# A change to a kernel

A Trainium2 kernel in Tile for eight cores. Each change is traced through the code before it is run; then its result is given, and at the end why.

## The reference

~~~python
import numpy as np
import jax
import jax.numpy as jnp
def _softmax(x, axis=-1):
    return jax.nn.softmax(x, axis=axis)
def _gelu(x):
    return jax.nn.gelu(x, approximate=True)
def _silu(x):
    return jax.nn.silu(x)
def _sigmoid(x):
    return jax.nn.sigmoid(x)
def _layernorm(x, axis=-1, eps=1e-05):
    m = jnp.mean(x, axis=axis, keepdims=True)
    v = jnp.var(x, axis=axis, keepdims=True)
    return (x - m) / jnp.sqrt(v + eps)
def _scatter_add(tgt, idx, src, axis=0):
    return tgt.at[idx].add(src)
def _segment_sum(src, seg, n):
    return jax.ops.segment_sum(src, seg, n)
kernel_name = 'mk_prb_d1_jaxref_r8_14e9fd'
def setup_float32(seed: int=0):
    np.random.seed(seed)
    _w = jnp.asarray
    def _L0_attn_setup():
        import jax, jax.numpy as jnp
        import numpy as np
        B, T = (4, 256)
        D_MODEL = 128
        N_HEADS = 8
        HEAD_DIM = 32
        KV_LRANK = 64
        def _orthogonalize_per_head(w):
            chunks = w.reshape(N_HEADS, HEAD_DIM, D_MODEL)
            def ns(m):
                A = m @ m.T
                Bm = 1.5 * jnp.eye(HEAD_DIM, dtype=m.dtype) - 0.5 * A
                return Bm @ m
            return jax.vmap(ns)(chunks).reshape(w.shape)
        key = jax.random.key(0)
        ks = jax.random.split(key, 6)
        def lin(k, out_dim, in_dim):
            bound = 1.0 / np.sqrt(in_dim)
            return jax.random.uniform(k, (out_dim, in_dim), jnp.float32, -bound, bound)
        Wq = _orthogonalize_per_head(lin(ks[0], N_HEADS * HEAD_DIM, D_MODEL))
        return {'x': jax.random.normal(ks[1], (B, T, D_MODEL), jnp.float32), 'Wq': Wq, 'Wkv_down': lin(ks[2], KV_LRANK, D_MODEL), 'Wk_up': lin(ks[3], N_HEADS * HEAD_DIM, KV_LRANK), 'Wv_up': lin(ks[4], N_HEADS * HEAD_DIM, KV_LRANK), 'Wo': lin(ks[5], D_MODEL, N_HEADS * HEAD_DIM)}
    _L0_attn_in = _L0_attn_setup()
    def _L0_ffn_setup():
        import jax, jax.numpy as jnp
        import numpy as np
        TOP_K = 2
        key = jax.random.key(0)
        ks = jax.random.split(key, 5)
        B, T, D, F, E = (2, 256, 128, 512, 8)
        x = jax.random.normal(ks[0], (B, T, D), dtype=jnp.float32)
        router_w = jax.random.normal(ks[1], (D, E + 1), dtype=jnp.float32) * 0.02
        router_b = jax.random.normal(ks[2], (E + 1,), dtype=jnp.float32) * 0.02
        w1 = jax.random.normal(ks[3], (E, D, F), dtype=jnp.float32) * 0.02
        w2 = jax.random.normal(ks[4], (E, F, D), dtype=jnp.float32) * 0.02
        return {'x': x, 'router_w': router_w, 'router_b': router_b, 'w1': w1, 'w2': w2}
    _L0_ffn_in = _L0_ffn_setup()
    _d = {'L0_attn_x': _L0_attn_in['x'], 'L0_attn_Wq': _L0_attn_in['Wq'], 'L0_attn_Wkv_down': _L0_attn_in['Wkv_down'], 'L0_attn_Wk_up': _L0_attn_in['Wk_up'], 'L0_attn_Wv_up': _L0_attn_in['Wv_up'], 'L0_attn_Wo': _L0_attn_in['Wo'], 'L0_ffn_router_w': _L0_ffn_in['router_w'], 'L0_ffn_router_b': _L0_ffn_in['router_b'], 'L0_ffn_w1': _L0_ffn_in['w1'], 'L0_ffn_w2': _L0_ffn_in['w2']}
    _x0 = _d['L0_attn_x']
    _d['L0_attn_x'] = jax.random.normal(jax.random.fold_in(jax.random.key(0), 1), (4, 1024, 128), dtype=_x0.dtype)
    del _x0
    return _d
def reference_float32(L0_attn_x, L0_attn_Wq, L0_attn_Wkv_down, L0_attn_Wk_up, L0_attn_Wv_up, L0_attn_Wo, L0_ffn_router_w, L0_ffn_router_b, L0_ffn_w1, L0_ffn_w2):
    def _L0_attn_ref(x, Wq, Wkv_down, Wk_up, Wv_up, Wo):
        import jax, jax.numpy as jnp
        import numpy as np
        B, T = (4, 256)
        D_MODEL = 128
        N_HEADS = 8
        HEAD_DIM = 32
        KV_LRANK = 64
        def _orthogonalize_per_head(w):
            chunks = w.reshape(N_HEADS, HEAD_DIM, D_MODEL)
            def ns(m):
                A = m @ m.T
                Bm = 1.5 * jnp.eye(HEAD_DIM, dtype=m.dtype) - 0.5 * A
                return Bm @ m
            return jax.vmap(ns)(chunks).reshape(w.shape)
        b, t, _ = x.shape
        q = (x @ Wq.T).reshape(b, t, N_HEADS, HEAD_DIM)
        kv_latent = x @ Wkv_down.T
        k = (kv_latent @ Wk_up.T).reshape(b, t, N_HEADS, HEAD_DIM)
        v = (kv_latent @ Wv_up.T).reshape(b, t, N_HEADS, HEAD_DIM)
        scale = HEAD_DIM ** (-0.5)
        scores = jnp.einsum('bqhd,bkhd->bhqk', q, k) * scale
        attn = jax.nn.softmax(scores, axis=-1)
        out = jnp.einsum('bhqk,bkhd->bqhd', attn, v)
        out = out.reshape(b, t, N_HEADS * HEAD_DIM)
        return out @ Wo.T
    def _L0_ffn_ref(x, router_w, router_b, w1, w2):
        import jax, jax.numpy as jnp
        import numpy as np
        TOP_K = 2
        E = w1.shape[0]
        logits = x @ router_w + router_b
        probs = jax.nn.softmax(logits, axis=-1)
        top_v, top_i = jax.lax.top_k(probs, TOP_K)
        gates = jnp.sum(jax.nn.one_hot(top_i, E + 1, dtype=x.dtype) * top_v[..., None], axis=-2)
        h = jax.nn.gelu(jnp.einsum('btd,edf->ebtf', x, w1), approximate=False)
        y = jnp.einsum('ebtf,efd->ebtd', h, w2)
        out = jnp.einsum('bte,ebtd->btd', gates[..., :E], y) + gates[..., E:] * x
        return out
    x = L0_attn_x
    xn = _layernorm(x, axis=-1)
    x = x + _L0_attn_ref(xn, L0_attn_Wq, L0_attn_Wkv_down, L0_attn_Wk_up, L0_attn_Wv_up, L0_attn_Wo) + _L0_ffn_ref(xn, L0_ffn_router_w, L0_ffn_router_b, L0_ffn_w1, L0_ffn_w2)
    return x
_drawn_inputs = setup_float32
def setup_float32(seed=0):
    import zlib
    import numpy as np
    out = dict(_drawn_inputs(seed))
    spreads = {}
    factors = {'L0_attn_Wq': 7.567,
     'L0_attn_Wkv_down': 7.632,
     'L0_attn_Wk_up': 7.562,
     'L0_attn_Wv_up': 6.046,
     'L0_attn_Wo': 6.062,
     'L0_ffn_router_b': 36.296,
     'L0_ffn_w1': 45.68,
     'L0_ffn_w2': 41.517,
     'L0_ffn_router_w': 8.0}
    for name, (base, spread) in spreads.items():
        noise = np.random.default_rng([zlib.crc32(name.encode()), seed]).standard_normal(out[name].shape)
        drawn = base * np.exp(spread * noise) if base else spread * noise
        out[name] = jnp.asarray(drawn.astype(out[name].dtype))
    for name, factor in factors.items():
        out[name] = (out[name] * factor).astype(out[name].dtype)
    return out
def setup_inputs():
    return {k: jnp.asarray(v).astype(jnp.bfloat16) for k, v in setup_float32(0).items()}
def reference(**inputs):
    out = reference_float32(**{k: v.astype(jnp.float32) for k, v in inputs.items()})
    return jax.tree.map(lambda v: v.astype(jnp.bfloat16), out)
~~~

## The kernel

This version passes the check below.

~~~python
from contextlib import ExitStack
import heapq
from concourse import mybir
import concourse.bass as bass
from concourse.kernels.custom_comms.operand import get_peer_info
from concourse.libnrt import PhysicalAddress
from concourse.masks import make_identity
from concourse.replica_groups import logical_to_physical_core_id
dt = mybir.dt
AF = mybir.ActivationFunctionType
ALU = mybir.AluOpType
AX = mybir.AxisListType
F32, BF, FH = dt.float32, dt.bfloat16, dt.float16
SCALE = 32 ** -0.5
ENGINES = {mybir.EngineType.PE, mybir.EngineType.Activation, mybir.EngineType.DVE, mybir.EngineType.Pool}
EULER = 2.718281828459045
def input_shard_spec():
    return {"L0_attn_x": (("core_a", "core_b"), "hbm", None)}
class Hold:
    def __init__(self, tag):
        self.tag, self.slot, self.want = tag, None, None
class Task:
    def __init__(self, **kw):
        self.__dict__.update(kw)
        self.end = None
class Sched:
    CROSS, SAME, SWITCH, URGENT, STARVE, BIAS = 0.2, 0.06, 0.105, 0.0, 0.3, 0.8
    def __init__(self, slots):
        self.free = {tag: [0.0] * n for tag, n in slots.items()}
        self.tasks = []
    def hold(self, tag):
        return Hold(tag)
    def add(self, eng, dur, fn, deps=(), prio=50, take=None, give=None, mode=0, after=0.0, feeds=None, half=None, self_arg=False):
        t = Task(eng=eng, dur=dur, fn=fn, deps=list(deps), prio=prio, take=take, give=give, mode=mode,
                 after=after, idx=len(self.tasks), feeds=feeds, half=half, sink=None, self_arg=self_arg)
        for d in t.deps:
            if d.feeds == eng and d.sink is None:
                d.sink = t
        self.tasks.append(t)
        return t
    def slot(self, t, now):
        ok = [i for i, x in enumerate(self.free[t.take.tag]) if x is not None and x <= now and t.take.want in (None, i)]
        return min(ok, key=lambda i: self.free[t.take.tag][i]) if ok else None
    def pick_pe(self, ready, mode, backlog, now):
        crit = [t for t in ready if t.prio < 10 and t.feeds is None]
        if crit:
            return crit[0]
        fill = [t for t in ready if t.feeds is None]
        best = {}
        for t in ready:
            if t.feeds is None or t.feeds in best:
                continue
            if t.half is not None and not (
                    mode == 1 or self.open_half == 1 - t.half or backlog["DVE"] < self.STARVE
                    or sum(x is not None and x <= now for x in self.free[t.take.tag]) > 1):
                continue
            best[t.feeds] = t
        slack = {}
        for f, t in best.items():
            slack[f] = backlog[f] - t.dur - (self.SWITCH if t.mode != mode else 0) - self.CROSS - (self.BIAS if f == "DVE" else 0)
        urgent = [f for f in best if slack[f] < self.URGENT]
        if urgent:
            return best[min(urgent, key=lambda f: slack[f])]
        same = [best[f] for f in ("DVE", "ACT") if f in best and best[f].mode == mode]
        if same:
            return same[0]
        same = [t for t in fill if t.mode == mode]
        if same:
            return same[0]
        if fill:
            return fill[0]
        for f in ("DVE", "ACT"):
            if f in best:
                return best[f]
        return None
    def run(self):
        todo = {}
        for t in self.tasks:
            todo.setdefault(t.eng, []).append(t)
        for q in todo.values():
            q.sort(key=lambda t: (t.prio, t.idx))
        idle = {e: 0.0 for e in todo}
        mode = 0
        now = 0.0
        left = len(self.tasks)
        fed = {"DVE": [], "ACT": []}
        self.open_half = None
        times = sorted({t.after for t in self.tasks})
        while left:
            for e, q in todo.items():
                if idle[e] > now:
                    continue
                ready = []
                for t in q:
                    if t.after > now or any(
                            d.end is None or d.end + (self.SAME if d.eng == e else self.CROSS) > now for d in t.deps):
                        continue
                    if t.take is not None and self.slot(t, now) is None:
                        continue
                    ready.append(t)
                    if e != "PE":
                        break
                if not ready:
                    continue
                t = ready[0]
                if e == "PE":
                    backlog = {}
                    for f in fed:
                        fed[f] = [x for x in fed[f] if x.end is None]
                        backlog[f] = max(0.0, idle[f] - now) + sum(x.dur for x in fed[f])
                    t = self.pick_pe(ready, mode, backlog, now)
                    if t is None:
                        continue
                if t.take is not None:
                    t.take.slot = self.slot(t, now)
                    self.free[t.take.tag][t.take.slot] = None
                dur = t.dur
                if e == "PE":
                    t.lead = 0 if self.open_half is None else 1 - self.open_half
                    if t.mode != 1 or t.mode != mode:
                        self.open_half, t.lead = None, 0
                    if t.half is not None:
                        if self.open_half == 1 - t.half:
                            dur, self.open_half = 0.02, None
                        else:
                            self.open_half = t.half
                    if t.mode != mode:
                        dur += self.SWITCH
                    mode = t.mode
                    if t.sink is not None:
                        fed[t.feeds].append(t.sink)
                t.end = now + dur
                idle[e] = t.end
                for x in (0.0, self.SAME, self.CROSS - 0.05, self.CROSS):
                    heapq.heappush(times, t.end + x)
                if t.give is not None:
                    self.free[t.give.tag][t.give.slot] = t.end + self.CROSS - 0.05
                t.fn(t) if t.self_arg else t.fn()
                q.remove(t)
                left -= 1
            while times and times[0] <= now + 1e-9:
                heapq.heappop(times)
            now = heapq.heappop(times) + 1e-9
def kernel(tc, ins, outs):
    nc = tc.nc
    out = outs[0]
    x = ins["L0_attn_x"]
    PE, ACT, DVE, POOL, SP = nc.tensor, nc.scalar, nc.vector, nc.gpsimd, nc.sync
    with ExitStack() as late, \
         tc.tile_pool(name="sb", bufs=1) as sb, \
         tc.tile_pool(name="pp", bufs=20) as pp, \
         tc.tile_pool(name="ps", bufs=1, space=bass.MemoryType.PSUM) as ps:
        slots = {"S": [ps.tile([128, 512], F32, name=f"S{i}") for i in range(3)],
                 "E": [ps.tile([128, 1024], F32, name=f"E{i}") for i in range(2)]}
        slots["S"].append(ps.tile([128, 512], F32, name="S3"))
        acc = slots["S"][3][:].rearrange("p (n d) -> p n d", n=4)
        def view(tag, i, dtype, width, rows=128):
            n = width // 2 if dtype in (BF, FH) else width
            ap = slots[tag][i][0:rows, 0:n]
            return ap.bitcast(dtype) if dtype in (BF, FH) else ap
        ACT.preload_act_table_set("natural_log_exp_and_others")
        x_own = sb.tile([128, 4, 128], BF, name="x_own")
        SP.dma_start(out=x_own[:], in_=x[0].rearrange("(p n) d -> p n d", p=128))
        x_peer = sb.tile([128, 4, 128], BF, name="x_peer")
        x_all = [x_own[:, n, :] for n in range(4)] + [x_peer[:, n, :] for n in range(4)]
        wku_r = sb.tile([128, 2, 64], BF, name="wku_r")
        SP.dma_start(out=wku_r[:], in_=ins["L0_attn_Wk_up"].rearrange("(j p) d -> p j d", p=128))
        wvu_r = sb.tile([128, 2, 64], BF, name="wvu_r")
        ACT.dma_start(out=wvu_r[:], in_=ins["L0_attn_Wv_up"].rearrange("(j p) d -> p j d", p=128))
        wkd = sb.tile([64, 128], BF, name="wkd")
        ACT.dma_start(out=wkd[:], in_=ins["L0_attn_Wkv_down"][:, :])
        wq_r = sb.tile([128, 2, 128], BF, name="wq_r")
        ACT.dma_start(out=wq_r[:], in_=ins["L0_attn_Wq"].rearrange("(j p) d -> p j d", p=128))
        rw = sb.tile([128, 9], BF, name="rw")
        SP.dma_start(out=rw[:], in_=ins["L0_ffn_router_w"][:, :])
        rb = sb.tile([1, 9], BF, name="rb")
        SP.dma_start(out=rb[:], in_=ins["L0_ffn_router_b"].rearrange("(a e) -> a e", a=1))
        w1 = sb.tile([128, 8, 512], BF, name="w1")
        w1v = ins["L0_ffn_w1"].rearrange("e d f -> d e f")
        for e in range(0, 8, 2):
            SP.dma_start(out=w1[:, e:e + 2, :], in_=w1v[:, e:e + 2])
        wo_r = sb.tile([128, 256], BF, name="wo_r")
        SP.dma_start(out=wo_r[:], in_=ins["L0_attn_Wo"][:, :])
        w2 = sb.tile([128, 8, 4, 128], BF, name="w2")
        w2v = ins["L0_ffn_w2"].rearrange("e (p c) d -> p e c d", c=4)
        SP.dma_start(out=w2[:, 0:4], in_=w2v[:, 0:4])
        SP.dma_start(out=w2[:, 4:8], in_=w2v[:, 4:8])
        with tc.manual_schedule(engines=ENGINES):
            wz = sb.tile([128, 512], BF, name="wz")
            DVE.memset(wz[:], 0.0)
            idb = sb.tile([128, 128], BF, name="idb")
            make_identity(nc, idb[:])
            epsb = sb.tile([128, 1], F32, name="epsb")
            DVE.memset(epsb[:], 1e-5)
            ones = sb.tile([128, 128], BF, name="ones")
            POOL.memset(ones[:], 1.0)
            wqT = sb.tile([128, 2, 128], FH, name="wqT")
            wkT = sb.tile([128, 2, 128], FH, name="wkT")
            idh = sb.tile([128, 128], FH, name="idh")
            POOL.tensor_copy(idh[:], idb[:])
            mask = sb.tile([128, 2], F32, name="mask")
            POOL.memset(mask[:], 0.0)
            kb = sb.tile([128, 2], F32, name="kb")
            POOL.memset(kb[:], 0.0)
            for r in range(4):
                POOL.memset(mask[32 * r:32 * r + 32, r % 2:r % 2 + 1], 1.0)
                POOL.memset(kb[32 * r:32 * r + 1, 1 - r % 2:2 - r % 2], 1.0)
            iot = sb.tile([128, 9], F32, name="iot")
            POOL.iota(iot[:], [[1, 9]], base=0, channel_multiplier=0, allow_small_or_imprecise_dtypes=True)
            mhalf = sb.tile([128, 4], F32, name="mhalf")
            POOL.memset(mhalf[:], -0.5)
            v = sb.tile([128, 8, 8, 33], FH, name="v")
            POOL.memset(v[:, :, :, 32:33], 1.0)
            nm = sb.tile([128, 4, 4, 128], FH, name="nm")
        every = [sb.tile([128, 8, 256], BF, name=f"every{k}") for k in range(2)]
        cc = late.enter_context(tc.collective(replica_groups=[list(range(8))], shared_outs=[x_peer[:], every[0][:], every[1][:]], sems=4))
        for arm in tc.SwitchCoreId([mybir.EngineType.Pool], n=128):
            first = arm.logical - arm.logical % 8
            there = PhysicalAddress.from_phys(logical_to_physical_core_id(first + (arm.logical % 8 ^ 1), arm.node_id_4))
            to, back = get_peer_info(arm.pa, there), get_peer_info(there, arm.pa)
            cc.remote_dma(x_peer[:].rearrange("p n d -> p (n d)"), x_own[:].rearrange("p n d -> p (n d)"), remote_sem=cc.sems[3],
                          pid=to.peer_pid, routing_id=to.peer_routing_id, dma_engine_mask=to.peer_dma_mask)
            cc.wait_inc(cc.sems[3], bin(back.peer_dma_mask).count("1"), acquire=[x_peer[:]])
        with tc.manual_schedule(engines=ENGINES):
            tw = slots["E"][1]
            def warm(k):
                for _ in range(k):
                    PE.matmul(tw[:, 0:512], wz[:, 0:128], wz[:], start=True, stop=True)
            st = sb.tile([128, 8, 6], F32, name="st")
            mv = sb.tile([128, 8, 2], F32, name="mv")
            rstd = sb.tile([128, 8], F32, name="rstd")
            lv = sb.tile([128, 8], F32, name="lv")
            nmr = sb.tile([128, 8], F32, name="nmr")
            xn = sb.tile([128, 8, 128], FH, name="xn")
            xnT = sb.tile([128, 1024], FH, name="xnT")
            xq = xnT[:, 0:512]
            def stats(g):
                for n in range(4 * g, 4 * g + 4):
                    DVE.bn_stats(st[:, n, :], x_all[n])
            def aggr(g):
                for n in range(4 * g, 4 * g + 4):
                    DVE.bn_aggr(mv[:, n, :], st[:, n, :])
            def root(g):
                s_ = slice(4 * g, 4 * g + 4)
                ACT.activation(lv[:, s_], mv[:, s_, 1], AF.Ln, bias=epsb[:])
                ACT.activation(rstd[:, s_], lv[:, s_], AF.Exp, scale=-0.5)
            def xn_dve(n):
                DVE.tensor_scalar(xn[:, n, :], x_all[n], mv[:, n, 0:1], rstd[:, n:n + 1], ALU.subtract, ALU.mult)
            def xn_act(n):
                ACT.activation(xn[:, n, :], x_all[n], AF.Identity, bias=nmr[:, n:n + 1], scale=rstd[:, n:n + 1])
            def mknmr(g):
                s_ = slice(4 * g, 4 * g + 4)
                DVE.scalar_tensor_tensor(nmr[:, s_], mv[:, s_, 0], -1.0, rstd[:, s_], ALU.mult, ALU.mult)
            warm(5)
            stats(0)
            aggr(0)
            t4 = view("S", 1, BF, 512)
            for n in range(2):
                PE.transpose(t4[:, n * 128:(n + 1) * 128], x_all[n], idb[:])
            t1 = view("S", 0, BF, 512, 64)
            for j in range(2):
                PE.transpose(t1[:, j * 128:(j + 1) * 128], wku_r[:, j, :], idb[:])
                PE.transpose(t1[:, 256 + j * 128:256 + (j + 1) * 128], wvu_r[:, j, :], idb[:])
            for n in range(2, 4):
                PE.transpose(t4[:, n * 128:(n + 1) * 128], x_all[n], idb[:])
            warm(1)
            xrT = sb.tile([128, 512], BF, name="xrT")
            wkvT = sb.tile([64, 512], BF, name="wkvT")
            DVE.tensor_copy(wkvT[:], t1)
            root(0)
            ACT.preload_act_table(AF.Gelu)
            t2 = view("S", 2, F32, 512)
            PE.matmul(t2, wkd[:], wkvT[:], start=True, stop=True)
            t0 = view("E", 0, BF, 256)
            t3 = [view("S", 3, FH, 256), view("E", 1, FH, 256)]
            wvT = sb.tile([128, 256], FH, name="wvT")
            lg = sb.tile([128, 6, 9], F32, name="lg")
            for n in range(3):
                xn_dve(n)
            POOL.tensor_scalar(xn[:, 3, :], x_all[3], mv[:, 3, 0:1], rstd[:, 3:4], ALU.subtract, ALU.mult)
            def t3_tp(k):
                for n in range(2 * k, 2 * k + 2):
                    PE.transpose(t3[k][:, n % 2 * 128:(n % 2 + 1) * 128], xn[:, n, :], idh[:])
            t3_tp(0)
            for j in range(2):
                PE.transpose(t0[:, j * 128:(j + 1) * 128], wq_r[:, j, :], idb[:])
            t3_tp(1)
            ACT.copy(wkT[:].rearrange("d g w -> d (g w)"), t2[:, 0:256])
            DVE.tensor_copy(xrT[:], t4)
            for k in range(2):
                DVE.tensor_copy(xnT[:, k * 256:(k + 1) * 256], t3[k])
            ACT.activation(wqT[:].rearrange("d g w -> d (g w)"), t0, AF.Copy, scale=SCALE)
            t5 = view("S", 0, F32, 96).rearrange("p (a b) -> p a b", a=6)
            for n in range(4):
                PE.matmul(t5[:, n, 0:9], xrT[:, n * 128:(n + 1) * 128], rw[:], start=True, stop=True)
            PE.matmul(t5[:, 4, 0:9], ones[:], rw[:], start=True, stop=True)
            PE.matmul(t5[:, 5, 0:9], ones[0:1, :], rb[:], start=True, stop=True)
            DVE.tensor_copy(lg[:], t5[:, :, 0:9])
            ACT.copy(wvT[:], t2[:, 256:512])
            sched = Sched({"S": 4, "E": 2})
            acc_hold = sched.hold("S")
            acc_hold.want = 3
            add = sched.add
            b49 = [128, 4, 9]
            lo, l1, l2, l3, u, ex, g1, g2, g, th_, den, num = [
                sb.tile(b49, F32, name=q) for q in ("lo", "l1", "l2", "l3", "u", "ex", "g1", "g2", "g", "th_", "den", "num")]
            m8 = sb.tile([128, 4, 8], F32, name="m8")
            i8 = sb.tile([128, 4, 8], dt.uint32, name="i8")
            i8f = sb.tile([128, 4, 2], F32, name="i8f")
            zs = sb.tile([128, 4], F32, name="zs")
            gb = sb.tile([128, 4, 8], BF, name="gb")
            gT = sb.tile([8, 512], BF, name="gT")
            G = sb.tile([128, 8, 512], BF, name="G")
            hT = sb.tile([128, 8, 4, 512], BF, name="hT")
            mx = sb.tile([128, 4, 2, 4, 2], F32, name="mx")
            woT = sb.tile([128, 2, 128], FH, name="woT")
            qall = sb.tile([128, 4, 512], FH, name="qall")
            qT = [qall[:, p, :] for p in range(4)]
            qA = [sb.tile([128, 512], FH, name=f"qA{p}") for p in range(4)]
            kT = [sb.tile([128, 1024], FH, name=f"kT{p}") for p in range(4)]
            gdram = nc.dram_tensor("gdram", [8, 512], BF)
            def f():
                POOL.tensor_tensor(l1[:], lg[:, 4:5, :].to_broadcast(b49), mv[:, 0:4, 0:1].to_broadcast(b49), ALU.mult)
                POOL.tensor_tensor(l2[:], lg[:, 0:4, :], l1[:], ALU.subtract)
                POOL.tensor_tensor(l3[:], l2[:], rstd[:, 0:4].unsqueeze(2).to_broadcast(b49), ALU.mult)
                POOL.tensor_tensor(lo[:], l3[:], lg[:, 5:6, :].to_broadcast(b49), ALU.add)
            r_lo = add("Pool", 0.8, f, prio=0)
            def f():
                for n in range(4):
                    DVE.max(m8[:, n, :], lo[:, n, :])
            r_mx = add("DVE", 0.31, f, [r_lo], prio=1)
            r_u = add("Pool", 0.3, lambda: POOL.tensor_tensor(u[:], lo[:], m8[:, :, 0:1].to_broadcast(b49), ALU.subtract), [r_mx], prio=0)
            r_th = add("ACT", 0.2, lambda: ACT.activation(th_[:], u[:], AF.Tanh, scale=0.5), [r_u], prio=0)
            def f():
                POOL.tensor_scalar(den[:], th_[:], -1.0, 1.0, ALU.mult, ALU.add)
                POOL.tensor_scalar(num[:], th_[:], 1.0, None, ALU.add)
            r_dn = add("Pool", 0.5, f, [r_th], prio=0)
            r_rc = add("DVE", 0.3, lambda: DVE.reciprocal(den[:], den[:]), [r_dn], prio=1)
            r_ex = add("Pool", 0.3, lambda: POOL.tensor_tensor(ex[:], num[:], den[:], ALU.mult), [r_rc], prio=0)
            def f():
                for n in range(4):
                    DVE.max_index(i8[:, n, :], m8[:, n, :], lo[:, n, :])
                DVE.tensor_copy(i8f[:], i8[:, :, 0:2])
            r_mi = add("DVE", 0.4, f, [r_mx], prio=2)
            def f():
                ib = iot[:].unsqueeze(1).to_broadcast(b49)
                DVE.tensor_tensor(g1[:], ib, i8f[:, :, 0:1].to_broadcast(b49), ALU.is_equal)
                DVE.tensor_tensor(g2[:], ib, i8f[:, :, 1:2].to_broadcast(b49), ALU.is_equal)
            r_eq = add("DVE", 0.22, f, [r_mi], prio=2)
            def f():
                DVE.tensor_reduce(zs[:], ex[:], AX.X, ALU.add)
                DVE.reciprocal(zs[:], zs[:])
            r_zs = add("DVE", 0.26, f, [r_ex], prio=1)
            def f():
                POOL.tensor_tensor(g1[:], g1[:], g2[:], ALU.add)
                POOL.tensor_tensor(g1[:], ex[:], g1[:], ALU.mult)
                POOL.tensor_tensor(g[:], g1[:], zs[:].unsqueeze(2).to_broadcast(b49), ALU.mult)
                POOL.tensor_copy(gb[:], g[:, :, 0:8])
            r_g = add("Pool", 1.1, f, [r_eq, r_zs], prio=0)
            nmset = add("Pool", 1.75, lambda: POOL.memset(nm[:], 0.0), [r_g], prio=3)
            h = sched.hold("S")
            def f(h=h):
                for n in range(4):
                    PE.transpose(view("S", h.slot, BF, 512, 8)[:, n * 128:(n + 1) * 128], gb[:, n, :], idb[:])
            r_gt = add("PE", 0.3, f, [r_g], prio=1, take=h)
            def f(h=h):
                DVE.tensor_copy(gT[:], view("S", h.slot, BF, 512, 8))
                SP.dma_start(out=gdram[:, :], in_=gT[:])
                for e in range(0, 8, 2):
                    SP.dma_start(out=G[:, e:e + 2, :], in_=gdram[e:e + 2, :].flatten().rearrange("(a n) -> a n", a=1).to_broadcast([128, 1024]).rearrange("p (e t) -> p e t", e=2))
            r_gv = add("DVE", 0.33, f, [r_gt], prio=1, give=h)
            Gd = [add(f"DMA{i}", 4.4 + 0.8 * i, lambda: None, [r_gv]) for i in range(4)]
            def f():
                for n in range(4, 8):
                    DVE.bn_stats(st[:, n, :], x_all[n])
            o_st = add("DVE", 0.82, f, prio=4)
            o_ag = add("DVE", 0.3, lambda: aggr(1), [o_st], prio=4)
            def f():
                POOL.tensor_scalar(lv[:, 4:8], mv[:, 4:8, 1], 1e-5, None, ALU.add)
                POOL.tensor_tensor(rstd[:, 4:8], lv[:, 4:8], mhalf[:], ALU.pow)
            o_rs = add("Pool", 1.3, f, [o_ag], prio=1)
            o_xn = [add("DVE", 0.23, lambda n=n: xn_dve(n), [o_rs], prio=5) for n in range(4, 8)]
            h = sched.hold("S")
            def f(h=h):
                for n in range(4):
                    PE.transpose(view("S", h.slot, FH, 512)[:, n * 128:(n + 1) * 128], xn[:, 4 + n, :], idh[:])
            o_tp = add("PE", 0.3, f, o_xn, prio=2, take=h)
            o_xT = add("DVE", 0.33, lambda h=h: DVE.tensor_copy(xnT[:, 512:1024], view("S", h.slot, FH, 512)), [o_tp], prio=3, give=h)
            def mm_k(out, p, c):
                PE.matmul(out, wkT[:, p, :], xnT[:, c * 512:(c + 1) * 512], start=True, stop=True)
            def mm_q(out, p):
                PE.matmul(out, wqT[:, p, :], xq, start=True, stop=True)
            def k_out(p, sl, src):
                ACT.activation(kT[p][:, sl], src, AF.Identity, bias=kb[:, p % 2:p % 2 + 1], scale=mask[:, p % 2:p % 2 + 1])
            def proj_v(gr, deps, prio):
                h = sched.hold("E")
                def f():
                    for n in range(4):
                        PE.matmul(slots["E"][h.slot][:, n * 256:(n + 1) * 256], xnT[:, (4 * gr + n) * 128:(4 * gr + n + 1) * 128], wvT[:], start=True, stop=True)
                a = add("PE", 0.526, f, deps, prio=prio, take=h, feeds="ACT")
                return add("ACT", 0.91, lambda: ACT.copy(v[:, 4 * gr:4 * gr + 4, :, 0:32], slots["E"][h.slot][:].rearrange("k (n h w) -> k n h w", n=4, w=32)),
                           [a], prio=prio, give=h)
            q_ok, k_ok = {}, {}
            h = sched.hold("S")
            a = add("PE", 0.263, lambda h=h: mm_k(view("S", h.slot, F32, 512), 0, 0), [], prio=0, take=h)
            k_ok[0, 0] = add("ACT", 0.66, lambda h=h: k_out(0, slice(0, 512), view("S", h.slot, F32, 512)), [a], prio=0)
            k10 = add("ACT", 0.66, lambda h=h: k_out(1, slice(0, 512), view("S", h.slot, F32, 512)), [k_ok[0, 0]], prio=4, give=h)
            h = sched.hold("S")
            a = add("PE", 0.263, lambda h=h: mm_q(view("S", h.slot, F32, 512), 0), [], prio=1, take=h)
            q_ok[0] = add("DVE", 0.6, lambda h=h: DVE.tensor_scalar(qT[0], view("S", h.slot, F32, 512), mask[:, 0:1], None, ALU.mult), [a], prio=0)
            q_ok[1] = add("DVE", 0.6, lambda h=h: DVE.tensor_scalar(qT[1], view("S", h.slot, F32, 512), mask[:, 1:2], None, ALU.mult), [q_ok[0]], prio=4, give=h)
            LANE = 100.0
            h = sched.hold("E")
            a = add("PE", 0.263, lambda h=h: mm_k(slots["E"][h.slot][:, 0:512], 0, 1), [o_xT], prio=3, take=h, feeds="ACT")
            k_ok[0, 1] = add("ACT", 0.66, lambda h=h: k_out(0, slice(512, 1024), slots["E"][h.slot][:, 0:512]), [a], prio=3)
            k_ok[1, 0] = k_ok[1, 1] = add("ACT", 0.66, lambda h=h: k_out(1, slice(512, 1024), slots["E"][h.slot][:, 0:512]), [k_ok[0, 1], k10], prio=4, give=h)
            h = sched.hold("E")
            a = add("PE", 0.263, lambda h=h: mm_q(slots["E"][h.slot][:, 0:512], 1), [], prio=LANE + 9.5, take=h, feeds="ACT")
            for p in (2, 3):
                a = q_ok[p] = add("ACT", 0.48, lambda p=p, h=h: ACT.activation(qT[p], slots["E"][h.slot][:, 0:512], AF.Copy, scale=mask[:, p % 2:p % 2 + 1]),
                                  [a], prio=LANE + 9.5, give=h if p == 3 else None)
            h = sched.hold("E")
            def f(h=h):
                for c in range(2):
                    mm_k(slots["E"][h.slot][:, c * 512:(c + 1) * 512], 1, c)
            a = add("PE", 0.526, f, [o_xT], prio=LANE + 11.7, take=h, feeds="ACT")
            for p in (2, 3):
                a = k_ok[p, 0] = k_ok[p, 1] = add("ACT", 1.09, lambda p=p, h=h: k_out(p, slice(0, 1024), slots["E"][h.slot][:]), [a], prio=LANE + 11.7, give=h if p == 3 else None)
            v_ok = [proj_v(gr, [o_xT], LANE + 13 + gr - 0.2) for gr in range(2)]
            gate_ok = {}
            g_last = None
            for i in range(16):
                e, c2 = divmod(i, 2)
                h = sched.hold("E")
                def f(e=e, c2=c2, h=h):
                    for j in range(2):
                        PE.matmul(slots["E"][h.slot][:, j * 512:(j + 1) * 512],
                                  w1[:, e, :].rearrange("d (p c) -> d c p", c=4)[:, 2 * c2 + j, :], xq, start=True, stop=True)
                a = add("PE", 0.526, f, [], prio=LANE + i, take=h, feeds="ACT")
                g_last = add("ACT", 0.904, lambda e=e, c2=c2, h=h: ACT.activation(
                    hT[:, e, 2 * c2:2 * c2 + 2, :], slots["E"][h.slot][:].rearrange("p (c t) -> p c t", c=2), AF.Gelu), [a], prio=LANE + i, give=h)
                def f(e=e, c2=c2):
                    POOL.tensor_tensor(hT[:, e, 2 * c2:2 * c2 + 2, :], hT[:, e, 2 * c2:2 * c2 + 2, :],
                                       G[:, e, :].unsqueeze(1).to_broadcast([128, 2, 512]), ALU.mult)
                gate_ok[i] = add("Pool", 2.12, f, [g_last, Gd[e // 2]], prio=10 + i)
            first = [True]
            acc0 = []
            into = [[], []]
            def acc_mm(n, lhsT, rhs):
                PE.matmul(acc[:, n, :], lhsT, rhs, start=first[0], stop=False, skip_group_check=True)
                first[0] = False
            def acc_add(k, dur, f, deps, prio):
                a = add("PE", dur, f, deps + acc0, prio=prio if acc0 else 2, take=None if acc0 else acc_hold)
                if not acc0:
                    acc0.append(a)
                into[k].append(a)
            def ffn2(k, deps):
                for i in range(32):
                    e, c = divmod(i, 4)
                    def f(e=e, c=c):
                        for n in (2 * k, 2 * k + 1):
                            acc_mm(n, hT[:, e, c, n * 128:(n + 1) * 128], w2[:, e, c, :])
                    acc_add(k, 0.132, f, [gate_ok[2 * e + c // 2]] + deps, 5000 + 100 * k + i)
            ffn2(0, [])
            h = sched.hold("E")
            def f(h=h):
                for j in range(2):
                    PE.transpose(view("E", h.slot, BF, 256)[:, j * 128:(j + 1) * 128], wo_r[:, 128 * j:128 * j + 128], idb[:])
            w_t = add("PE", 0.15, f, [], prio=LANE + 15.5, take=h, feeds="ACT")
            w_ok = add("ACT", 0.3, lambda h=h: ACT.copy(woT[:].rearrange("a p d -> a (p d)"), view("E", h.slot, BF, 256)), [w_t], prio=LANE + 15.5, give=h)
            groups = [(p, tuple(range(4))) for p in range(2)] + [(p, ns) for ns in ((0, 1), (2, 3)) for p in (2, 3)]
            at = [sb.tile([128, 4, 2, 2, 32], FH, name=f"at{gr}") for gr in range(2)]
            n1 = [[] for _ in range(4)]
            wo_late = []
            sidx = 0
            xi = 0
            for p, ns in groups:
                w = 128 * len(ns)
                lo_t = 128 * ns[0]
                tag = f"{p}_{ns[0]}"
                reds = []
                order = [(n, c) for c in range(2) for n in ns] if p == 0 else [(n, c) for n in ns for c in range(2)]
                for n, c in order:
                    for hd in range(2):
                        h = sched.hold("S")
                        def f(p=p, n=n, c=c, hd=hd, h=h):
                            PE.matmul(view("S", h.slot, F32, 512), qT[p][64 * hd:64 * hd + 64, n * 128:(n + 1) * 128],
                                      kT[p][64 * hd:64 * hd + 64, c * 512:(c + 1) * 512], start=True, stop=True)
                        a = add("PE", 0.263, f, [q_ok[p], k_ok[p, c]], prio=10 + 0.01 * sidx, take=h, mode=1, feeds="DVE", half=hd)
                        def f(p=p, n=n, c=c, hd=hd, h=h):
                            DVE.tensor_reduce(mx[:, p, c, n, hd:hd + 1], view("S", h.slot, F32, 512), AX.X, ALU.max, negate=True)
                        reds.append(add("DVE", 0.598, f, [a], prio=10 + 0.01 * sidx, give=h))
                        sidx += 1
                def f(p=p, ns=ns):
                    s_ = slice(ns[0], ns[-1] + 1)
                    DVE.tensor_tensor(nm[:, p].rearrange("q n (a b) -> q n a b", a=2)[:, s_, :, 32 * (1 - p % 2)], mx[:, p, 0, s_], mx[:, p, 1, s_], ALU.min)
                fa = add("DVE", 0.08, f, reds + [nmset], prio=0)
                h = sched.hold("S")
                def f(p=p, ns=ns, h=h, w=w):
                    for j, n in enumerate(ns):
                        PE.transpose(view("S", h.slot, FH, w)[:, j * 128:(j + 1) * 128], nm[:, p, n, :], idh[:])
                fb = add("PE", 0.07 * len(ns), f, [fa], prio=0, take=h)
                def f(p=p, h=h, w=w, lo_t=lo_t):
                    DVE.tensor_tensor(qA[p][:, lo_t:lo_t + w], view("S", h.slot, FH, w), qT[p][:, lo_t:lo_t + w], ALU.add)
                fc = add("DVE", 0.09 + 0.06 * len(ns), f, [fb], prio=0, give=h)
                kpu = 4 // len(ns)
                xs, Ps = [], []
                for kt in range(0, 8, kpu):
                    h = sched.hold("E")
                    def f(t, p=p, kt=kt, h=h, kpu=kpu, lo_t=lo_t, w=w):
                        for j in range(kpu):
                            for hd in (t.lead, 1 - t.lead):
                                PE.matmul(slots["E"][h.slot][:, hd * 512 + j * w:hd * 512 + (j + 1) * w],
                                          kT[p][64 * hd:64 * hd + 64, (kt + j) * 128:(kt + j + 1) * 128],
                                          qA[p][64 * hd:64 * hd + 64, lo_t:lo_t + w], start=True, stop=True)
                    a = add("PE", 0.283, f, [fc, k_ok[p, 1]], prio=LANE + 20 + xi, take=h, mode=1, feeds="ACT", self_arg=True)
                    cell = {}
                    def f(h=h, kpu=kpu, w=w, cell=cell):
                        cell["P"] = pp.tile([128, 2, 512], BF, name="P")
                        ACT.activation(cell["P"][:], slots["E"][h.slot][:].rearrange("k (h t) -> k h t", h=2), AF.Exp)
                    x_ = add("ACT", 0.904 + (1.3 if xi == 0 else 0), f, [a, g_last], prio=LANE + 20 + xi, give=h)
                    xs.append(x_)
                    Ps.append(cell)
                    xi += 1
                hv = sched.hold("S")
                prev = None
                nu = len(xs)
                for i in range(nu):
                    def f(p=p, i=i, kpu=kpu, ns=ns, hv=hv, Ps=Ps, nu=nu, w=w):
                        av = view("S", hv.slot, F32, len(ns) * 66).rearrange("q (n h w) -> q n h w", n=len(ns), h=2)
                        P = Ps[i]["P"]
                        for j in range(kpu):
                            for m in range(len(ns)):
                                for hd in range(2):
                                    PE.matmul(av[:, m, hd, :], P[:, hd, j * w + m * 128:j * w + (m + 1) * 128], v[:, i * kpu + j, 4 * (p // 2) + p % 2 + 2 * hd, :],
                                              start=(i == 0 and j == 0 and m == 0 and hd == 0), stop=(i == nu - 1 and j == kpu - 1), skip_group_check=True)
                    deps = [xs[i], v_ok[0], v_ok[1]]
                    if i == 0:
                        deps.append(xs[nu - 3])
                    else:
                        deps.append(prev)
                    prev = add("PE", 0.2, f, deps, prio=5 if i == 0 else 50, take=hv if i == 0 else None)
                R = sb.tile([128, len(ns), 2], F32, name=f"R{tag}")
                def f(p=p, ns=ns, hv=hv, R=R):
                    av = view("S", hv.slot, F32, len(ns) * 66).rearrange("q (n h w) -> q n h w", n=len(ns), h=2)
                    DVE.reciprocal(R[:], av[:, :, :, 32])
                    DVE.tensor_tensor(at[p // 2][:, ns[0]:ns[-1] + 1, :, p % 2], av[:, :, :, 0:32], R[:].unsqueeze(3).to_broadcast([128, len(ns), 2, 32]), ALU.mult)
                n1[p].append(add("DVE", 0.25 + 0.075 * len(ns), f, [prev], prio=3, give=hv))
                if p % 2 == 0:
                    continue
                gr = p // 2
                aT = sb.tile([128, w], FH, name=f"aT{tag}")
                h = sched.hold("S")
                def f(ns=ns, h=h, w=w, gr=gr):
                    for j, n in enumerate(ns):
                        PE.transpose(view("S", h.slot, FH, w)[:, j * 128:(j + 1) * 128], at[gr][:, n].rearrange("q p h w -> q (p h w)"), idh[:])
                n2 = add("PE", 0.07 * len(ns), f, n1[p - 1][-1:] + n1[p][-1:], prio=4, take=h)
                if p == 1:
                    n3 = add("ACT", 0.48, lambda h=h, w=w, aT=aT: ACT.copy(aT[:], view("S", h.slot, FH, w)), [n2], prio=3, give=h)
                else:
                    n3 = add("DVE", 0.2, lambda h=h, w=w, aT=aT: DVE.tensor_copy(aT[:], view("S", h.slot, FH, w)), [n2], prio=2, give=h)
                for k in range(2):
                    if 2 * k not in ns:
                        continue
                    def f(k=k, gr=gr, ns=ns, aT=aT):
                        for n in (2 * k, 2 * k + 1):
                            j = n - ns[0]
                            acc_mm(n, aT[:, j * 128:(j + 1) * 128], woT[:, gr, :])
                    wo_late.append((k, f, [n3, w_ok], p))
            ffn2(1, [])
            for k, f, deps, p in wo_late:
                acc_add(k, 0.14, f, deps, 4 if p == 3 else 60)
            base = sb.tile([128, 4, 128], F32, name="base")
            def f():
                POOL.tensor_tensor(base[:], xn[:, 0:4], g[:, :, 8:9].to_broadcast([128, 4, 128]), ALU.mult)
                POOL.tensor_tensor(base[:], base[:], x_own[:], ALU.add)
            based = add("Pool", 2.2, f, [r_g], prio=9)
            parts = [(0, slice(0, 128)), (1, slice(0, 64)), (1, slice(64, 128))]
            res = [sb.tile([128, 256], BF, name=f"res{k}") for k in range(2)]
            for k in range(2):
                def f(k=k):
                    DVE.tensor_tensor(res[k][:].rearrange("p (n d) -> p n d", n=2), acc[:, 2 * k:2 * k + 2], base[:, 2 * k:2 * k + 2], ALU.add)
                r_ = add("DVE", 0.33, f, into[k] + [based], prio=1)
                for i, (kk, sl) in enumerate(parts):
                    if kk == k:
                        add("Pool", 0.1, lambda k=k, i=i, sl=sl: cc.remote_dma_broadcast_einops(every[k][sl], res[k][sl], remote_sem=cc.sems[i], repeat="R p f -> S p R f"), [r_], prio=2000 + i)
            sched.run()
            for i, (k, sl) in enumerate(parts):
                cc.wait_inc(cc.sems[i], 16, acquire=[every[k][sl]])
        late.close()
        ov = out.rearrange("b (h p k n) d -> k p (b h) (n d)", h=2, p=128, k=2, n=2)
        for k, sl in parts:
            SP.dma_start(out=ov[k][sl], in_=every[k][sl])
~~~

## The check

Each version is built for the chip and then run in the instruction-level simulator with its race detector on. The run must end, and the outputs must be finite and agree with the reference within bounds. A version can fail by a data race, a semaphore race, a deadlock, NaN or inf, wrong values, a read of memory that it has not written, or a refusal by the build. The simulator fills memory that was never written with NaN and refuses most reads of bytes that still belong to an earlier tile. Tile gives a tile its slot at its first write; tiles of one tag take their slots in the order in which the code first writes them, while other ready work may be reordered; a deadlock over slots is found when the kernel is built.

## Change 1, to the kernel above

~~~diff
--- before.py
+++ after.py
@@ -180,7 +180,10 @@
         for e in range(0, 8, 2):
             SP.dma_start(out=w1[:, e:e + 2, :], in_=w1v[:, e:e + 2])
         wo_r = sb.tile([128, 256], BF, name="wo_r")
-        SP.dma_start(out=wo_r[:], in_=ins["L0_attn_Wo"][:, :])
+        for j in range(2):
+            for s_ in range(2):
+                SP.dma_start(out=wo_r[:, 128 * j + 64 * s_:128 * j + 64 * s_ + 64].rearrange("d (h w) -> d h w", h=2),
+                             in_=ins["L0_attn_Wo"].rearrange("d (j h s w) -> d j s h w", j=2, h=2, s=2)[:, j, s_])
         w2 = sb.tile([128, 8, 4, 128], BF, name="w2")
         w2v = ins["L0_ffn_w2"].rearrange("e (p c) d -> p e c d", c=4)
         SP.dma_start(out=w2[:, 0:4], in_=w2v[:, 0:4])
@@ -209,8 +212,7 @@
             POOL.iota(iot[:], [[1, 9]], base=0, channel_multiplier=0, allow_small_or_imprecise_dtypes=True)
             mhalf = sb.tile([128, 4], F32, name="mhalf")
             POOL.memset(mhalf[:], -0.5)
-            v = sb.tile([128, 8, 8, 33], FH, name="v")
-            POOL.memset(v[:, :, :, 32:33], 1.0)
+            v = sb.tile([128, 8, 8, 32], FH, name="v")
             nm = sb.tile([128, 4, 4, 128], FH, name="nm")
         every = [sb.tile([128, 8, 256], BF, name=f"every{k}") for k in range(2)]
         cc = late.enter_context(tc.collective(replica_groups=[list(range(8))], shared_outs=[x_peer[:], every[0][:], every[1][:]], sems=4))
@@ -398,7 +400,7 @@
                     for n in range(4):
                         PE.matmul(slots["E"][h.slot][:, n * 256:(n + 1) * 256], xnT[:, (4 * gr + n) * 128:(4 * gr + n + 1) * 128], wvT[:], start=True, stop=True)
                 a = add("PE", 0.526, f, deps, prio=prio, take=h, feeds="ACT")
-                return add("ACT", 0.91, lambda: ACT.copy(v[:, 4 * gr:4 * gr + 4, :, 0:32], slots["E"][h.slot][:].rearrange("k (n h w) -> k n h w", n=4, w=32)),
+                return add("ACT", 0.91, lambda: ACT.copy(v[:, 4 * gr:4 * gr + 4], slots["E"][h.slot][:].rearrange("k (n h w) -> k n h w", n=4, w=32)),
                            [a], prio=prio, give=h)
             q_ok, k_ok = {}, {}
             h = sched.hold("S")
@@ -469,7 +471,7 @@
             w_t = add("PE", 0.15, f, [], prio=LANE + 15.5, take=h, feeds="ACT")
             w_ok = add("ACT", 0.3, lambda h=h: ACT.copy(woT[:].rearrange("a p d -> a (p d)"), view("E", h.slot, BF, 256)), [w_t], prio=LANE + 15.5, give=h)
             groups = [(p, tuple(range(4))) for p in range(2)] + [(p, ns) for ns in ((0, 1), (2, 3)) for p in (2, 3)]
-            at = [sb.tile([128, 4, 2, 2, 32], FH, name=f"at{gr}") for gr in range(2)]
+            aTs = {}
             n1 = [[] for _ in range(4)]
             wo_late = []
             sidx = 0
@@ -525,40 +527,34 @@
                 hv = sched.hold("S")
                 prev = None
                 nu = len(xs)
+                own, oth = 64 * (p % 2), 64 * (1 - p % 2)
                 for i in range(nu):
-                    def f(p=p, i=i, kpu=kpu, ns=ns, hv=hv, Ps=Ps, nu=nu, w=w):
-                        av = view("S", hv.slot, F32, len(ns) * 66).rearrange("q (n h w) -> q n h w", n=len(ns), h=2)
+                    def f(p=p, i=i, kpu=kpu, hv=hv, Ps=Ps, nu=nu, w=w, own=own, oth=oth):
+                        av = view("S", hv.slot, F32, w)
                         P = Ps[i]["P"]
                         for j in range(kpu):
-                            for m in range(len(ns)):
-                                for hd in range(2):
-                                    PE.matmul(av[:, m, hd, :], P[:, hd, j * w + m * 128:j * w + (m + 1) * 128], v[:, i * kpu + j, 4 * (p // 2) + p % 2 + 2 * hd, :],
-                                              start=(i == 0 and j == 0 and m == 0 and hd == 0), stop=(i == nu - 1 and j == kpu - 1), skip_group_check=True)
+                            for r, hd, lhsT in [(own, 0, None), (own + 32, 1, None), (oth, 0, ones[:, 0:32]), (oth + 32, 1, ones[:, 0:32])]:
+                                PE.matmul(av[r:r + 32, :], v[:, i * kpu + j, 4 * (p // 2) + p % 2 + 2 * hd, :] if lhsT is None else lhsT,
+                                          P[:, hd, j * w:(j + 1) * w], start=(i == 0 and j == 0), stop=(i == nu - 1 and j == kpu - 1), skip_group_check=True)
                     deps = [xs[i], v_ok[0], v_ok[1]]
                     if i == 0:
                         deps.append(xs[nu - 3])
                     else:
                         deps.append(prev)
-                    prev = add("PE", 0.2, f, deps, prio=5 if i == 0 else 50, take=hv if i == 0 else None)
-                R = sb.tile([128, len(ns), 2], F32, name=f"R{tag}")
-                def f(p=p, ns=ns, hv=hv, R=R):
-                    av = view("S", hv.slot, F32, len(ns) * 66).rearrange("q (n h w) -> q n h w", n=len(ns), h=2)
-                    DVE.reciprocal(R[:], av[:, :, :, 32])
-                    DVE.tensor_tensor(at[p // 2][:, ns[0]:ns[-1] + 1, :, p % 2], av[:, :, :, 0:32], R[:].unsqueeze(3).to_broadcast([128, len(ns), 2, 32]), ALU.mult)
-                n1[p].append(add("DVE", 0.25 + 0.075 * len(ns), f, [prev], prio=3, give=hv))
+                    prev = add("PE", 0.24, f, deps, prio=5 if i == 0 else 50, take=hv if i == 0 else None, mode=2)
+                gr = p // 2
+                if p % 2 == 0:
+                    aTs[gr, lo_t] = sb.tile([128, w], FH, name=f"aT{tag}")
+                aT = aTs[gr, lo_t]
+                R = sb.tile([128, w], F32, name=f"R{tag}")
+                def f(hv=hv, R=R, aT=aT, w=w, own=own, oth=oth):
+                    av = view("S", hv.slot, F32, w)
+                    DVE.reciprocal(R[own:own + 64, :], av[oth:oth + 64, :])
+                    DVE.tensor_tensor(aT[own:own + 64, :], av[own:own + 64, :], R[own:own + 64, :], ALU.mult)
+                n1[p].append(add("DVE", 0.13 + w / 426, f, [prev], prio=3, give=hv))
                 if p % 2 == 0:
                     continue
-                gr = p // 2
-                aT = sb.tile([128, w], FH, name=f"aT{tag}")
-                h = sched.hold("S")
-                def f(ns=ns, h=h, w=w, gr=gr):
-                    for j, n in enumerate(ns):
-                        PE.transpose(view("S", h.slot, FH, w)[:, j * 128:(j + 1) * 128], at[gr][:, n].rearrange("q p h w -> q (p h w)"), idh[:])
-                n2 = add("PE", 0.07 * len(ns), f, n1[p - 1][-1:] + n1[p][-1:], prio=4, take=h)
-                if p == 1:
-                    n3 = add("ACT", 0.48, lambda h=h, w=w, aT=aT: ACT.copy(aT[:], view("S", h.slot, FH, w)), [n2], prio=3, give=h)
-                else:
-                    n3 = add("DVE", 0.2, lambda h=h, w=w, aT=aT: DVE.tensor_copy(aT[:], view("S", h.slot, FH, w)), [n2], prio=2, give=h)
+                n3s = [n1[p - 1][-1], n1[p][-1]]
                 for k in range(2):
                     if 2 * k not in ns:
                         continue
@@ -566,7 +562,7 @@
                         for n in (2 * k, 2 * k + 1):
                             j = n - ns[0]
                             acc_mm(n, aT[:, j * 128:(j + 1) * 128], woT[:, gr, :])
-                    wo_late.append((k, f, [n3, w_ok], p))
+                    wo_late.append((k, f, n3s + [w_ok], p))
             ffn2(1, [])
             for k, f, deps, p in wo_late:
                 acc_add(k, 0.14, f, deps, 4 if p == 3 else 60)
~~~

### Trace

1. Hunks in order.
 - (a) `wo_r` is filled by four DMAs instead of one, with its columns permuted.
 - (b) `v` loses its 33rd column and the memset of ones.
 - (c) The copy in `proj_v` writes all of `v[:, 4*gr:4*gr+4]`.
 - (d) The `at` tiles go; a dict `aTs` appears.
 - (e) The P·V matmuls swap operands and write four 32-partition strips of an S bank, with `mode=2`. `R` becomes [128, w]. The DVE normalises straight into `aT`. The transpose `n2` and copy `n3` go.
 - (f) `wo_late` depends on `n3s`.

2. Hunk (a), column order. The source view `"d (j h s w) -> d j s h w"` has j=h=s=2, so w=32, and its head is 4j+2h+s. Each DMA fills columns 128j+64s+32h+w.
 - First trip j=0, s=0: columns 0..63 get heads 0 and 2.
 - Second, s=1: columns 64..127 get heads 1 and 3.
 - Last, j=1, s=1: columns 192..255 get heads 5 and 7.
 All 256 columns are written once. Both sides are [128, 2, 32], with a contiguous last dimension and partitions in dim 0. The transposes then put column 128j+r on row r of `woT[:, j, :]`.

3. Does that row order match `aT`? Group p uses head `4 * (p // 2) + p % 2 + 2 * hd`, so j=p//2, s=p%2, h=hd. Its result lands at `own + 32*hd` with own=64*(p%2), which is row 64s+32h+w. For p=1, hd=1: head 3, rows 96..127; `wo_r` columns 96..127 hold head 3 (s=1, h=1). For p=2, hd=0: head 4, rows 0..31 with `woT[:, 1]`; column 128 holds head 4. The orders agree.

4. Hunks (b) and (c): does anything still read column 32 of `v`? The only reader is the new matmul, `v[:, i*kpu+j, head, :]`, now [128, 32]. The two `proj_v` copies cover indices 0..3 and 4..7, and both sides of the copy are [128, 4, 8, 32]. Every byte is written, and `v_ok[0], v_ok[1]` stand in `deps`.

5. Matmul shapes. `P` is [128 keys, 2, 512]. The E bank for head hd is filled at `hd*512 + j*w`, so `P[:, hd, j*w:(j+1)*w]` is keys by w queries. With lhsT [128, 32] the output is [32, w], which `av[r:r+32, :]` is. For p=0: w=512, kpu=1, nu=8. For p=2: w=256, kpu=2, nu=4, key tile i*2+j running 0..7. Output is at most 512 fp32, one bank. `ones[:, 0:32]` is BF, written by `POOL.memset(ones[:], 1.0)` early, and `P` is BF. `v` (FH) with `P` (BF) was already the pair, with the roles swapped.

6. Which strip gets what? For p=0, own=0 and oth=64: rows 0 and 32 take heads hd=0,1; rows 64 and 96 take the ones products for hd=0,1. For p=1 the halves swap. Every row of a ones strip is the sum over keys for that head, replicated 32 times.

7. Four starts in one bank: does one clear another's bits? `start=(i == 0 and j == 0)` fires once per strip, at 0, 32, 64 and 96. The Trainium skill (PSUM) states that `first_mm` clears the bank only on the 32-partition quadrants written. Each strip is exactly one quadrant, so no strip clears another. At i=0, j=1 for p=2 no start is set and the bits are set, so it adds; at i=3, j=1 the stop comes. M=32 leaves no inactive partition in a quadrant. A collision between strips? All four use K=128, so they differ by column tile, not row tile.

8. Is a strip at 96 legal without an explicit tile position? The Trainium skill (TensorE) allows output start partitions 0/32/64/96 for column tiles, with the position following from the output's start. No printed line shows how the builder derives it at 96. This stays a residual risk.

9. Normalising: `DVE.reciprocal(R[own:own + 64, :], av[oth:oth + 64, :])`. For p=0 it reads partitions 64..127 and writes 0..63, a shift by two quadrants with 64 lanes. There is a single PSUM input, and the skill's Vector page restricts differing quadrants only between two SBUF inputs; its held rule treats input and output quadrants separately. R row own+32*hd+w receives 1/sum of head hd, matching `av[own+32*hd+w]`. The `tensor_tensor` then has one PSUM and one SBUF input, both starting at own, with SBUF output. Only the written half of `R` is read. Its read of `R` follows a DVE write, and Tile inserts that wait.

10. `aTs` keys in group order: (0,0) made at p=0 and used at p=1; (1,0) made at (2,(0,1)) and used at (3,(0,1)); (1,256) made at (2,(2,3)) and used at (3,(2,3)). The names aT0_0, aT2_0, aT2_2 are distinct. Rows 0..63 come from the even p and 64..127 from the odd. `n3s = [n1[p - 1][-1], n1[p][-1]]` names both writers before `acc_mm` reads all 128 rows. For ns=(2,3), j=n-2 gives columns 0..255 of that tile. Head normalisation now precedes Wo exactly as before.

11. Does `mode=2` stall the list scheduler or the 20 `P` slots? `Sched` does not count `P` slots, so PE order must keep P·V less than about 20 exps behind. The i=0 task has prio 5 and is taken as `crit`. Later ones have prio 50. In mode 0, `same` can prefer ready `ffn2` tasks, but each score feed moves to mode 1, where no filler matches and, when no feed is picked, `fill[0]` picks prio 50 ahead of 60 and 5000; in mode 2, unless a `crit` task or an urgent feed goes first, `same` then picks P·V while any is ready. All 64 `ffn2` tasks last about 8.4, while 20 exps last about 18, and the gates arrive one per 2.12. The lag stays below 20.

12. S slots: with `acc` holding slot 3 and two `hv` held, one remains for scores and `fb`. An `hv` is taken only after `xs[nu - 3]`, so that group's `fc` is done; its remaining work needs E slots alone and ends in `give=hv`. One S hold per pair has been removed, so pressure falls.

13. Space: R adds 2·2048+4·1024 = 8192 bytes per partition against removals of about 2 KiB. The tiles come to roughly 160 KiB per partition, well under 208 KiB.

14. Weighing: layout, accumulation bits, producers and slot order all close. The riskiest new access is the set of 32-partition strips sharing one bank, closed by `start=(i == 0 and j == 0)` with one quadrant per strip. What remains is a builder refusal of the strip at 96 or of the shifted reciprocal, neither of which a printed line supports. The forecast is a pass.

Verdict before the run: it passes the check (chance of passing: 76 in 100).

### Result

The version passed the check.

## Why change 1 passed

A near version gave wrong values:

~~~text
AssertionError: relative error 5.747240e-01 > 2e-2
assert 0.574724013655025 < 0.02
~~~

From that version to this one:

~~~diff
--- before.py
+++ after.py
@@ -181,5 +181,8 @@
             SP.dma_start(out=w1[:, e:e + 2, :], in_=w1v[:, e:e + 2])
         wo_r = sb.tile([128, 256], BF, name="wo_r")
-        SP.dma_start(out=wo_r[:], in_=ins["L0_attn_Wo"][:, :])
+        for j in range(2):
+            for s_ in range(2):
+                SP.dma_start(out=wo_r[:, 128 * j + 64 * s_:128 * j + 64 * s_ + 64].rearrange("d (h w) -> d h w", h=2),
+                             in_=ins["L0_attn_Wo"].rearrange("d (j h s w) -> d j s h w", j=2, h=2, s=2)[:, j, s_])
         w2 = sb.tile([128, 8, 4, 128], BF, name="w2")
         w2v = ins["L0_ffn_w2"].rearrange("e (p c) d -> p e c d", c=4)
~~~

The riskiest point is the contraction with Wo. The changed P·V writes its output already transposed: group p puts its heads on `aT` rows from `own = 64 * (p % 2)`, at `own` and `own + 32`, and each head index is `4 * (p // 2) + p % 2 + 2 * hd`. So for each p//2 the rows hold heads 0, 2, 1, 3 (plus 4), not 0, 1, 2, 3. The removed `at` tile, `[128, 4, 2, 2, 32]` indexed `[:, ns[0]:ns[-1] + 1, :, p % 2]` and rearranged `"q p h w -> q (p h w)"`, had restored natural order.

`acc_mm(n, aT[...], woT[:, gr, :])` sums over those rows, so `woT` must have the same order. The four DMAs with `"d (j h s w) -> d j s h w"` give it: column 128j+64s+32h+w holds head 4j+2h+s. The rule comes from the code.

The near version differs only in that load. With plain `ins["L0_attn_Wo"][:, :]`, rows 32..63 (head 2) meet head 1's weights and rows 64..95 (head 1) meet head 2's; likewise heads 5 and 6. Everything is written and finite, hence only `relative error 5.747240e-01 > 2e-2`.

The four column strips share a bank, each with its own start; per the Trainium skill (PSUM), a start clears only the quadrants written.

The trace in hindsight. The forecast was right. Step 3 decides it, with step 2: "The orders agree" is what the near version's failure confirms, since undoing the permuted load alone gives wrong values.

Step 12's "One S hold per pair has been removed" is true. The removed `h = sched.hold("S")` for `n2` stood after `if p % 2 == 0: continue`, so it ran for p=1, (3,(0,1)) and (3,(2,3)): one per odd group, three holds in all, which is one per even/odd pair of groups. 

Step 11's durations are estimates from the printed costs. The pass settles its doubt about `P` slots and step 8's about the strip at 96, and the shifted reciprocal of step 9, for build and simulator only; the chip is not run.

To carry over. When a change makes matmuls write attention output already transposed, derive the head on each output row from the strip offsets and check that the weight contracted over those rows is loaded in that same head order.
